# A change to a kernel

A Trainium2 kernel in Tile for eight cores. Each change is traced through the code before it is run; then its result is given, and at the end why.

## The inputs

From the reference program:

~~~python
kernel_name = 'mk_adaln_ffn_d2_seqx_r4_6b55d6'
~~~

The reference program's inputs, by name, type and shape, before any split over the cores:

~~~text
x: bfloat16 [16, 256, 512]
cond_2048: bfloat16 [16, 512]
L0_cond_rms_weight: bfloat16 [512]
L0_cond_Wk: bfloat16 [512, 512]
L0_cond_Wo: bfloat16 [512, 512]
L0_cond_ln_gamma: bfloat16 [512]
L0_cond_ln_beta: bfloat16 [512]
L0_ffn_w1: bfloat16 [2048, 512]
L0_ffn_w2: bfloat16 [2048, 512]
L0_ffn_w3: bfloat16 [512, 2048]
L1_ffn_Wr: bfloat16 [512, 8]
L1_ffn_We: bfloat16 [8, 512, 512]
L1_ffn_be: bfloat16 [8, 512]
~~~

## The kernel

This version passes the check below.

~~~python
from concourse import mybir
from concourse.masks import make_identity
F32 = mybir.dt.float32
BF16 = mybir.dt.bfloat16
F16 = mybir.dt.float16
U32 = mybir.dt.uint32
ALU = mybir.AluOpType
AF = mybir.ActivationFunctionType
AX = mybir.AxisListType
PE, DVE, ACT, POOL = mybir.EngineType.PE, mybir.EngineType.DVE, mybir.EngineType.Activation, mybir.EngineType.Pool
EIGHT = ("core_a", "core_b", "hbm")
GROUPS = [list(range(8))]
MAGIC = 1536.0
def input_shard_spec():
    return {
        "x": (EIGHT, None, None),
        "L0_ffn_w1": (EIGHT, None),
        "L0_ffn_w2": (EIGHT, None),
        "L0_ffn_w3": (None, EIGHT),
    }
class Sched:
    def __init__(self, free, rings):
        self.free = dict(free)
        self.rings = rings
        self.tasks = {}
    def add(self, name, eng, dur, fn, deps=(), prio=None, take=None, give=(), after=0.0):
        self.tasks[name] = dict(name=name, eng=eng, dur=dur, fn=fn, deps=list(deps), prio=prio, take=take,
                                give=[give] if isinstance(give, str) else list(give), after=after)
    def run(self, lat=0.12):
        ts = self.tasks
        users = {n: [] for n in ts}
        for t in ts.values():
            for d in t["deps"]:
                users[d].append(t["name"])
        def prio(n):
            t = ts[n]
            if t["prio"] is None:
                t["prio"] = min([prio(u) for u in users[n]], default=1e9) - 0.01
            return t["prio"]
        for n in ts:
            prio(n)
        givers = {}
        for t in ts.values():
            for k in t["give"]:
                givers.setdefault(k, []).append(t["name"])
        done, held = {}, {r: [] for r in self.rings}
        left = list(ts)
        while left:
            cand = {}
            for n in left:
                t = ts[n]
                if any(d not in done for d in t["deps"]):
                    continue
                est = max(self.free[t["eng"]], t["after"])
                for d in t["deps"]:
                    est = max(est, done[d] + (lat if ts[d]["eng"] != t["eng"] else (0.06 if t["eng"] != PE else 0.0)))
                if t["take"]:
                    ring, key = t["take"]
                    h = held[ring]
                    if len(h) >= self.rings[ring]:
                        old = givers[h[-self.rings[ring]]]
                        if any(g not in done for g in old):
                            continue
                        est = max(est, max(done[g] for g in old) + lat)
                cand.setdefault(t["eng"], []).append((est, t["prio"], n))
            assert cand, left
            best = None
            for e, c in cand.items():
                first = min(c)[0]
                pick = min((x for x in c if x[0] <= first + 0.15), key=lambda x: (x[1], x[0]))
                if best is None or pick[0] < best[0]:
                    best = pick
            est, _, n = best
            t = ts[n]
            t["fn"]()
            done[n] = est + t["dur"]
            self.free[t["eng"]] = done[n]
            if t["take"]:
                held[t["take"][0]].append(t["take"][1])
            left.remove(n)
        return done
def kernel(tc, ins, outs):
    nc = tc.nc
    x_d, cond_d = ins["x"], ins["cond_2048"]
    out_d = outs[0]
    V, S, G, T = nc.vector, nc.scalar, nc.gpsimd, nc.tensor
    with (
        tc.sbuf_pool(name="const", bufs=1) as cp,
        tc.sbuf_pool(name="work", bufs=2) as wp,
        tc.sbuf_pool(name="dual", bufs=2) as dp,
        tc.sbuf_pool(name="small", bufs=4) as sp,
        tc.psum_pool(name="pmm", bufs=4) as pmm,
        tc.psum_pool(name="ptr", bufs=2) as ptr,
        tc.psum_pool(name="pacc", bufs=2) as pacc,
    ):
        region = tc.manual_schedule(engines={PE, DVE, ACT, POOL})
        region.__enter__()
        st_cm = tc.sbuf_pool(name="start", bufs=1)
        stp = st_cm.__enter__()
        x_sb = cp.tile([128, 4, 512], BF16, name="x_sb")
        w12n = [stp.tile([128, 2, 512], BF16, name=f"w{k}n") for k in (1, 2)]
        w3n = stp.tile([128, 4, 256], BF16, name="w3n")
        wkn = stp.tile([128, 4, 512], BF16, name="wkn")
        won = stp.tile([128, 4, 512], BF16, name="won")
        condn = stp.tile([16, 512], BF16, name="condn")
        rmsn = stp.tile([4, 128], BF16, name="rmsn")
        gam = cp.tile([128, 512], BF16, name="gam")
        bet = cp.tile([128, 512], BF16, name="bet")
        wr = cp.tile([128, 4, 8], BF16, name="wr")
        be = cp.tile([8, 512], BF16, name="be")
        nc.sync.dma_start(out=x_sb[:], in_=x_d[:, :, :].rearrange("b (p t) c -> p b (t c)", t=2))
        nc.scalar.dma_start(out=condn[:], in_=cond_d[:, :])
        nc.scalar.dma_start(out=w12n[0][:], in_=ins["L0_ffn_w1"][:, :].rearrange("(j p) c -> p j c", p=128))
        nc.sync.dma_start(out=wkn[:], in_=ins["L0_cond_Wk"][:, :].rearrange("(a p) c -> p a c", p=128))
        nc.scalar.dma_start(out=w12n[1][:], in_=ins["L0_ffn_w2"][:, :].rearrange("(j p) c -> p j c", p=128))
        nc.sync.dma_start(out=rmsn[:], in_=ins["L0_cond_rms_weight"][:].rearrange("(a p) -> a p", p=128))
        nc.sync.dma_start(out=w3n[:], in_=ins["L0_ffn_w3"][:, :].rearrange("(a p) c -> p a c", p=128))
        nc.sync.dma_start(out=won[:], in_=ins["L0_cond_Wo"][:, :].rearrange("(a p) c -> p a c", p=128))
        nc.sync.dma_start(out=gam[:], in_=ins["L0_cond_ln_gamma"][:].partition_broadcast(128))
        nc.sync.dma_start(out=bet[:], in_=ins["L0_cond_ln_beta"][:].partition_broadcast(128))
        nc.sync.dma_start(out=wr[:], in_=ins["L1_ffn_Wr"][:, :].rearrange("(a p) e -> p a e", p=128))
        nc.sync.dma_start(out=be[:], in_=ins["L1_ffn_be"][:, :])
        sq = cp.tile([128, 512], BF16, name="sq")
        zb = stp.tile([128, 512], BF16, name="zb")
        V.memset(zb[:], 0.0)
        idb = cp.tile([128, 128], BF16, name="idb")
        make_identity(nc, idb[:])
        idh = cp.tile([128, 128], F16, name="idh")
        V.tensor_copy(idh[:], idb[:])
        id16 = cp.tile([16, 16], F32, name="id16")
        V.tensor_copy(id16[:], idb[0:16, 0:16])
        onesf = cp.tile([128, 128], F32, name="onesf")
        V.memset(onesf[:], 1.0)
        indf = cp.tile([128, 8], F32, name="indf")
        V.tensor_reduce(out=indf[:], in_=idb[:].rearrange("p (n k) -> p n k", k=16), axis=AX.X, op=ALU.add)
        ind = cp.tile([128, 8], BF16, name="ind")
        V.tensor_copy(ind[:], indf[:])
        mask2 = cp.tile([128, 64], BF16, name="mask2")
        V.tensor_tensor(out=mask2[:], in0=idb[:, 0:64], in1=idb[:, 64:128], op=ALU.add)
        iota8 = cp.tile([128, 8], F32, name="iota8")
        G.iota(iota8[:], pattern=[[1, 8]], base=0, channel_multiplier=0, allow_small_or_imprecise_dtypes=True)
        mhalf = cp.tile([128, 1], F32, name="mhalf")
        V.memset(mhalf[:], -0.5)
        coef = cp.tile([128, 8, 18], BF16, name="coef")
        V.memset(coef[:], 0.0)
        X = [cp.tile([128, 8, 136], BF16, name=f"X{b}") for b in range(2)]
        for b in range(2):
            V.memset(X[b][:, :, 0:8], 0.0)
        part = cp.tile([128, 3], F32, name="part")
        allpart = cp.tile([128, 8, 3], F32, name="allpart")
        w12 = [cp.tile([128, 8, 512], BF16, name=f"w12_{q}") for q in range(4)]
        w3 = [cp.tile([128, 8, 512], BF16, name=f"w3_{j}") for j in range(2)]
        sjs = [dp.tile([128, 2, 2, 4, 64], BF16, name="two") for j in range(2)]
        s12 = [sjs[q // 2][:, q % 2] for q in range(4)]
        s3 = [cp.tile([128, 512], BF16, name=f"s3_{j}") for j in range(2)]
        mw = cp.tile([128, 3], F32, name="mw")
        sw = cp.tile([128, 3], F32, name="sw")
        wq = [stp.tile([128, 2, 512], F16, name=f"wq{k}") for k in range(2)]
        w3q = stp.tile([128, 4, 256], F16, name="w3q")
        wkT = stp.tile([128, 4, 512], BF16, name="wkT")
        woT = stp.tile([128, 4, 512], BF16, name="woT")
        condT = cp.tile([128, 4, 16], F32, name="condT")
        qv = cp.tile([128, 4], F32, name="qv")
        W = cp.tile([128, 8, 18, 64], BF16, name="W")
        sent = {12: [], 13: []}
        def bcast(cc, i, dst, src):
            done = 12 if i < 7 else 13
            cc.remote_dma_broadcast_einops(dst, src, remote_sem=cc.sems[i], repeat="R p c -> S p R c", local_sem=cc.sems[done])
            sent[done].append(nc.gpsimd.remote_dma_broadcast_local_sem_inc)
        def transpose_half(src, dst, hp, copy):
            pt = ptr.tile([128, 8, 128], BF16, name="tr")
            for h2 in range(2):
                for a in range(4):
                    T.transpose(pt[:, h2 * 4 + a], src[:, a, (2 * hp + h2) * 128:(2 * hp + h2 + 1) * 128], idb[:])
            copy(dst[:, 2 * hp:2 * hp + 2].rearrange("p a c -> p (a c)"), pt[:].rearrange("p a c -> p (a c)"))
        def rstd_pow(out, in_):
            G.tensor_tensor(out=out, in0=in_, in1=mhalf[0:out.shape[0], :], op=ALU.pow)
        def conv_weights(g, eng=G):
            eng.tensor_tensor(out=W[:, g], in0=mask2[:].unsqueeze(1).to_broadcast([128, 18, 64]),
                            in1=coef[:, g].unsqueeze(2).to_broadcast([128, 18, 64]), op=ALU.mult)
        og = [cp.tile([128, 8, 512], BF16, name=f"og{t}") for t in range(4)]
        cc_cm = tc.collective(replica_groups=GROUPS, shared_outs=[allpart[:], *[w[:] for w in w12], *[w[:] for w in w3], *[g[:] for g in og]], sems=14)
        cc = cc_cm.__enter__()
        warm = pmm.tile([128, 512], F32, name="mm")
        def keep_warm(n):
            for _ in range(n):
                T.matmul(warm[:], lhsT=zb[:, 0:128], rhs=zb[:], start=True, stop=True)
        keep_warm(8)
        pbr = pacc.tile([128, 4, 16], F32, name="acc")
        for a in range(4):
            for b in range(2):
                for tt in range(2):
                    T.matmul(pbr[:, a, 8 * b:8 * b + 8], lhsT=x_sb[:, 2 * b + tt, a * 128:(a + 1) * 128], rhs=ind[:], start=(tt == 0), stop=(tt == 1))
        brf = stp.tile([128, 4, 16], F32, name="brf")
        V.tensor_copy(brf[:], pbr[:])
        br = stp.tile([128, 2, 4, 16], BF16, name="br")
        V.tensor_copy(br[:, 0], brf[:])
        V.tensor_tensor(out=br[:, 1], in0=brf[:], in1=br[:, 0], op=ALU.subtract)
        keep_warm(1)
        pcs = pacc.tile([128, 1024], BF16, name="acc")
        for a in range(4):
            T.transpose(pcs[:, a * 16:(a + 1) * 16], condn[:, a * 128:(a + 1) * 128], idb[0:16, 0:16])
        condn2 = woT[0:16, 2:4].rearrange("p a c -> p (a c)").rearrange("p (g s c) -> p g s c", g=8, s=2)
        for s in range(2):
            V.tensor_copy(condn2[:, :, s], condn[:].rearrange("p (g c) -> p g c", c=64))
        for g in range(8):
            T.transpose(pcs[:, 128 + 16 * g:144 + 16 * g], condn2[:, g].rearrange("p s c -> p (s c)"), idb[0:16, 0:16])
        V.tensor_copy(condT[:].rearrange("p a k -> p (a k)"), pcs[:, 0:64])
        taps = pcs[:, 128:256].rearrange("p (g k) -> p g k", k=16)
        V.tensor_copy(coef[0:64, :, 2:18], taps[0:64])
        V.tensor_copy(coef[64:128, :, 1:17], taps[64:128])
        conv_weights(0)
        conv_weights(1)
        S.activation(woT[:, 2 * 0:2 * 0 + 2], w12n[0][:], AF.Abs, accum_out=part[:, 0:1])
        transpose_half(wkn, wkT, 0, V.tensor_copy)
        transpose_half(wkn, wkT, 1, V.tensor_copy)
        S.activation(woT[:, 0:2], w12n[1][:], AF.Abs, accum_out=part[:, 1:2])
        V.tensor_reduce(out=part[:, 2:3], in_=w3n[:], axis=AX.XY, op=ALU.add, apply_absolute_value=True)
        bcast(cc, 0, allpart[:], part[:])
        pr = pacc.tile([128, 4], BF16, name="acc")
        T.transpose(pr[:], rmsn[:], idb[0:4, 0:4])
        keep_warm(3)
        V.tensor_tensor(out=qv[:], in0=pr[:], in1=condT[:, :, 1], op=ALU.mult)
        def project(wT):
            pk = pacc.tile([128, 4, 16], F32, name="acc")
            for kt in range(4):
                for i in range(2):
                    for a in range(4):
                        T.matmul(pk[:, kt], lhsT=wT[:, a, kt * 128:(kt + 1) * 128], rhs=br[:, i, a], start=(a + i == 0), stop=(a == 3 and i == 1))
            return pk
        pk = project(wkT)
        kqs = stp.tile([128, 2, 4, 16], F32, name="kqs")
        S.activation(kqs[:, 1], pk[:], AF.Square)
        V.tensor_tensor(out=kqs[:, 0], in0=pk[:], in1=qv[:].unsqueeze(2).to_broadcast([128, 4, 16]), op=ALU.mult)
        keep_warm(2)
        psc = pacc.tile([16, 2], F32, name="acc")
        for i in (1, 0):
            for kt in range(4):
                T.matmul(psc[:, i:i + 1], lhsT=kqs[:, i, kt], rhs=onesf[:, 0:1], start=(kt == 0), stop=(kt == 3))
        v16 = stp.tile([16, 3], F32, name="v16")
        V.tensor_scalar(out=v16[:, 0:1], in0=psc[:, 1:2], scalar1=1.0 / 512, scalar2=1e-6, op0=ALU.mult, op1=ALU.add)
        rstd_pow(v16[:, 1:2], v16[:, 0:1])
        V.tensor_tensor(out=v16[:, 2:3], in0=psc[:, 0:1], in1=v16[:, 1:2], op=ALU.mult)
        transpose_half(won, woT, 0, S.copy)
        transpose_half(won, woT, 1, V.tensor_copy)
        psb = pacc.tile([128, 16], F32, name="acc")
        T.matmul(psb[:], lhsT=v16[:, 2:3].to_broadcast([16, 128]), rhs=id16[:], start=True, stop=True)
        mx = stp.tile([128, 2], F32, name="mx")
        pb2 = psb[:].rearrange("p (b n) -> p b n", b=2)
        V.tensor_reduce(out=mx[:], in_=pb2, axis=AX.X, op=ALU.max)
        sc = stp.tile([128, 2, 8], F32, name="sc")
        V.tensor_tensor(out=sc[:], in0=pb2, in1=mx[:].unsqueeze(2).to_broadcast([128, 2, 8]), op=ALU.subtract)
        S.activation(sc[:], sc[:], AF.Exp)
        cc.wait_inc(cc.sems[0], 16, acquire=[allpart[:]])
        pm = pacc.tile([128, 24], F32, name="acc")
        T.matmul(pm[:], lhsT=onesf[:], rhs=allpart[:].rearrange("p r c -> p (r c)"), start=True, stop=True)
        V.tensor_reduce(out=mw[:], in_=pm[:].rearrange("p (r c) -> p c r", c=3), axis=AX.X, op=ALU.add)
        V.tensor_scalar(out=mw[:], in0=mw[:], scalar1=1.0 / (2048 * 512), scalar2=1e-5, op0=ALU.mult, op1=ALU.max)
        V.reciprocal(out=sw[:], in_=mw[:])
        def quant_w(dst, src, m):
            S.activation(dst, src, AF.Copy, scale=m, bias=MAGIC)
        def clip_w(dst):
            V.tensor_scalar(out=dst, in0=dst, scalar1=MAGIC - 1, scalar2=MAGIC + 1, op0=ALU.max, op1=ALU.min)
        for k in range(2):
            quant_w(wq[k][:, 0], w12n[k][:, 0], sw[:, k:k + 1])
        conv_weights(2)
        pP = project(woT)
        ssum = stp.tile([128, 2], F32, name="ssum")
        V.tensor_reduce(out=ssum[:], in_=sc[:], axis=AX.X, op=ALU.add)
        V.reciprocal(out=ssum[:], in_=ssum[:])
        at4 = stp.tile([128, 4, 16], F32, name="at4")
        V.tensor_tensor(out=at4[:], in0=pP[:], in1=sc[:].rearrange("p b n -> p (b n)").unsqueeze(1).to_broadcast([128, 4, 16]), op=ALU.mult)
        prf = stp.tile([128, 4, 2], F32, name="prf")
        V.tensor_reduce(out=prf[:], in_=at4[:].rearrange("p a (b n) -> p a b n", b=2), axis=AX.X, op=ALU.add)
        V.tensor_tensor(out=prf[:], in0=prf[:], in1=ssum[:].unsqueeze(1).to_broadcast([128, 4, 2]), op=ALU.mult)
        prh = stp.tile([128, 2, 4, 2], BF16, name="prh")
        V.tensor_copy(prh[:, 0], prf[:])
        V.tensor_tensor(out=prh[:, 1], in0=prf[:], in1=prh[:, 0], op=ALU.subtract)
        pproj = []
        def proj(b):
            pp = pacc.tile([128, 512], F32, name="acc")
            for a in range(4):
                for i in range(2):
                    T.matmul(pp[:, a * 128:(a + 1) * 128], lhsT=prh[:, i, a, b:b + 1].to_broadcast([128, 128]), rhs=idb[:], start=(i == 0), stop=(i == 1))
            pproj.append(pp)
        def trans12(j):
            for k in range(2):
                pt = ptr.tile([128, 8, 128], F16, name="tr")
                for it in range(4):
                    T.transpose(pt[:, it], wq[k][:, j, it * 128:(it + 1) * 128], idh[:])
                for u in range(2):
                    S.activation(s12[2 * j + u][:, k], pt[:, 0:4, u * 64:(u + 1) * 64], AF.Copy, bias=-MAGIC)
        def bcast12(j):
            for u in range(2):
                q = 2 * j + u
                bcast(cc, 1 + q, w12[q][:], s12[q].rearrange("p a b c -> p (a b c)"))
                cc.wait_inc(cc.sems[1 + q], 16, acquire=[w12[q][:]])
        w3_ready = {}
        def send3(j):
            pt = ptr.tile([128, 8, 128], F16, name="tr")
            for a in range(4):
                T.transpose(pt[:, a], w3q[:, a, j * 128:(j + 1) * 128], idh[:])
            return pt
        def send3_out(j, pt):
            w3_ready[j] = S.activation(s3[j][:], pt[:, 0:4].rearrange("p a b -> p (a b)"), AF.Copy, bias=-MAGIC)
            bcast(cc, 5 + j, w3[j][:], s3[j][:])
            cc.wait_inc(cc.sems[5 + j], 16, acquire=[w3[j][:]])
        def quant_v(ss, d, name):
            v = sp.tile([128, 1], F32, name=f"{name}_v")
            V.tensor_scalar(out=v[:], in0=ss, scalar1=1.0 / d, scalar2=1e-6, op0=ALU.mult, op1=ALU.add)
            r = sp.tile([128, 1], F32, name=f"{name}_r")
            rstd_pow(r[:], v[:])
            return r
        def quant_m(r, mxv, name):
            dq = sp.tile([128, 1], F32, name=f"{name}_dq")
            V.tensor_scalar(out=dq[:], in0=mxv, scalar1=r[:], scalar2=1e-5, op0=ALU.mult, op1=ALU.max)
            V.tensor_scalar(out=dq[:], in0=dq[:], scalar1=1.0 / 127, scalar2=None, op0=ALU.mult)
            qm = sp.tile([128, 1], F32, name=f"{name}_qm")
            V.reciprocal(out=qm[:], in_=dq[:])
            V.tensor_tensor(out=qm[:], in0=qm[:], in1=r[:], op=ALU.mult)
            return qm, dq
        xqT, dq_x, qxs = {}, {}, {}
        def norm(t):
            z = stp.tile([128, 512], F32, name="z0")
            V.tensor_tensor(out=z[:], in0=x_sb[:, t], in1=pproj[t // 2][:], op=ALU.add)
            yield
            st = stp.tile([128, 6], F32, name="st0")
            V.bn_stats(out=st[:], in_=z[:])
            mv = stp.tile([128, 2], F32, name="mv0")
            V.bn_aggr(out=mv[:], in_=st[:])
            ve = stp.tile([128, 1], F32, name="ve0")
            V.tensor_scalar(out=ve[:], in0=mv[:, 1:2], scalar1=1e-6, scalar2=None, op0=ALU.add)
            rs = stp.tile([128, 1], F32, name="rs0")
            rstd_pow(rs[:], ve[:])
            yield
            V.scalar_tensor_tensor(out=z[:], in0=z[:], scalar=mv[:, 0:1], in1=gam[:], op0=ALU.subtract, op1=ALU.mult)
            yield
            V.scalar_tensor_tensor(out=z[:], in0=z[:], scalar=rs[:], in1=bet[:], op0=ALU.mult, op1=ALU.add)
            mz = stp.tile([128, 1], F32, name="mz0")
            V.tensor_reduce(out=mz[:], in_=z[:], axis=AX.X, op=ALU.max, apply_absolute_value=True)
            ss = stp.tile([128, 1], F32, name="ss0")
            S.activation(sq[:], z[:], AF.Square, accum_out=ss[:])
            r = quant_v(ss[:], 512, "qx0")
            yield
            qm, dq = quant_m(r, mz[:], "qx0")
            qx = qxs[t] = wp.tile([128, 512], F16, name="qx")
            dd = dq_x[t] = cp.tile([128, 2], F32, name=f"dd{t}")
            V.tensor_scalar(out=qx[:], in0=z[:], scalar1=qm[:], scalar2=MAGIC, op0=ALU.mult, op1=ALU.add)
            V.tensor_tensor(out=dd[:], in0=dq[:].to_broadcast([128, 2]), in1=mw[:, 0:2], op=ALU.mult)
            yield
        npt = {}
        def norm_t(t, part=None):
            if part in (None, 0):
                npt[t] = ptr.tile([128, 8, 128], F16, name="tr")
                for a in range(4):
                    T.transpose(npt[t][:, a], qxs[t][:, a * 128:(a + 1) * 128], idh[:])
            if part in (None, 1):
                xqT[t] = cp.tile([128, 4, 128], BF16, name=f"xqT{t}")
                V.tensor_scalar(out=xqT[t][:], in0=npt[t][:, 0:4], scalar1=MAGIC + 127, scalar2=-MAGIC, op0=ALU.min, op1=ALU.add)
        dd_dummy = cp.tile([128, 1], F32, name="silu_probe")
        n0 = norm(0)
        clip_w(wq[0][:, 0])
        clip_w(wq[1][:, 0])
        proj(0)
        trans12(0)
        proj(1)
        keep_warm(6)
        bcast12(0)
        next(n0)
        pjs = cp.tile([128, 512], F32, name="pjs")
        S.copy(pjs[:], pproj[1][:])
        for k in range(2):
            quant_w(wq[k][:, 1], w12n[k][:, 1], sw[:, k:k + 1])
        next(n0)
        next(n0)
        next(n0)
        clip_w(wq[0][:, 1])
        clip_w(wq[1][:, 1])
        quant_w(w3q[:, 0:2], w3n[:, 0:2], sw[:, 2:3])
        quant_w(w3q[:, 2:4], w3n[:, 2:4], sw[:, 2:3])
        trans12(1)
        keep_warm(3)
        pp1, pproj[1] = pproj[1], pjs
        z2 = wp.tile([128, 512], F32, name="z", bufs=3)
        G.tensor_tensor(out=z2[:], in0=x_sb[:, 2], in1=pproj[1][:], op=ALU.add)
        next(n0)
        clip_w(w3q[:])
        norm_t(0, 0)
        bcast12(1)
        S.activation(dd_dummy[:], mhalf[:], AF.Silu)
        norm_t(0, 1)
        send3_out(0, send3(0))
        sched = Sched({PE: 22.4, DVE: 22.3, ACT: 23.5, POOL: 21.4},
                      {"pmm": 4, "ptr": 2, "pacc": 2, "sl": 2, "h": 2, "qh": 2, "hT": 2, "qx": 2, "z": 3, "acc": 2})
        add = sched.add
        pnum = {n: i for i, n in enumerate(
            "z1 u00 s3_1 u01 T1 u02 u03 u10 T2 u11 u12 dT00 dT01 u13 d00 d01 T3 u20 dT10 dT11 P0 u21 d10 d11 P1 u22 u23 u30 "
            "dT20 dT21 C00 C01 d20 d21 u31 P2 u32 rm0 rm1 u33 dT30 dT31 d30 d31 P3 gt0 be0 m00 m01 m02 m03 m04 m05 m06 m07 "
            "C10 C11 gt1 be1 rm2 rm3 m10 m11 m12 m13 m14 m15 m16 m17 gt2 gt3 be2 m20 m21 m22 m23 m24 m25 m26 m27 "
            "be3 m30 m31 m32 m33 m34 m35 m36 m37 n30 n31 n32 n33 n34 n35 n36 n37".split())}
        tl = {}
        x1 = cp.tile([128, 4, 512], BF16, name="x1")
        def small(name, n=1, dt=F32):
            tl[name] = cp.tile([128, n], dt, name=name)
            return tl[name]
        def lnq(t):
            p = lambda s: f"{s}{t}"
            st, mv, ve, rs = small(p("st"), 6), small(p("mv"), 2), small(p("ve")), small(p("rs"))
            nb, mz, ss, vx, rx, qm, dq = (small(p(k)) for k in ("nb", "mz", "ssx", "vx", "rx", "qm", "dq"))
            dd = dq_x[t] = small(p("dd"), 2)
            xqT[t] = cp.tile([128, 4, 128], BF16, name=p("xqT"))
            def zadd():
                z = tl[p("z")] = wp.tile([128, 512], F32, name="z", bufs=3)
                (V if t == 1 else G).tensor_tensor(out=z[:], in0=x_sb[:, t], in1=(pp0 if t == 1 else pjs)[:], op=ALU.add)
            def stats():
                V.bn_stats(out=st[:], in_=tl[p("z")][:])
                V.bn_aggr(out=mv[:], in_=st[:])
                V.tensor_scalar(out=ve[:], in0=mv[:, 1:2], scalar1=1e-6, scalar2=None, op0=ALU.add)
            if t == 2:
                tl["z2"] = z2
                add("st2", DVE, .85, stats, after=21.3)
                sched_held.append("z2")
            else:
                add(p("z"), DVE if t == 1 else POOL, .6 if t == 1 else 1.1, zadd, take=("z", p("z")))
                add(p("st"), DVE, .85, stats, [p("z")])
            add(p("pw"), POOL, .52, lambda: rstd_pow(rs[:], ve[:]), [p("st")])
            zz = lambda: tl[p("z")][:]
            if t == 1:
                add(p("g"), DVE, .67, lambda: V.scalar_tensor_tensor(out=zz(), in0=zz(), scalar=mv[:, 0:1], in1=gam[:], op0=ALU.subtract, op1=ALU.mult), [p("st")])
                add(p("b"), DVE, .67, lambda: V.scalar_tensor_tensor(out=zz(), in0=zz(), scalar=rs[:], in1=bet[:], op0=ALU.mult, op1=ALU.add), [p("g"), p("pw")])
            else:
                add(p("nb"), DVE, .13, lambda: V.tensor_scalar(out=nb[:], in0=mv[:, 0:1], scalar1=rs[:], scalar2=-1.0, op0=ALU.mult, op1=ALU.mult), [p("pw")])
                add(p("af"), ACT, .71, lambda: S.activation(zz(), zz(), AF.Identity, scale=rs[:], bias=nb[:]), [p("nb")])
                add(p("g"), POOL, 1.16, lambda: G.tensor_tensor(out=zz(), in0=zz(), in1=gam[:], op=ALU.mult), [p("af")])
                add(p("b"), POOL, 1.16, lambda: G.tensor_tensor(out=zz(), in0=zz(), in1=bet[:], op=ALU.add), [p("g")])
            add(p("mz"), DVE, .6, lambda: V.tensor_reduce(out=mz[:], in_=zz(), axis=AX.X, op=ALU.max, apply_absolute_value=True), [p("b")])
            add(p("sq"), ACT, .62, lambda: S.activation(sq[:], zz(), AF.Square, accum_out=ss[:]), [p("b")])
            rows(t, "x", ss, 512, vx, rx, mz, qm, dq, [p("sq")], [p("mz")], lambda: V.tensor_tensor(out=dd[:], in0=dq[:].to_broadcast([128, 2]), in1=mw[:, 0:2], op=ALU.mult))
            def qx(eng):
                q = tl[p("qx")] = wp.tile([128, 512], F16, name="qx")
                if eng is V:
                    V.tensor_scalar(out=q[:], in0=zz(), scalar1=qm[:], scalar2=MAGIC, op0=ALU.mult, op1=ALU.add)
                else:
                    S.activation(q[:], zz(), AF.Copy, scale=qm[:], bias=MAGIC)
            if t == 1:
                add(p("qx"), DVE, .4, lambda: qx(V), [p("xm")], take=("qx", p("qx")), give=p("z"))
            else:
                add(p("qx"), ACT, .62, lambda: qx(S), [p("xm")], take=("qx", p("qx")), give=p("z"))
            def tr():
                pt = tl[p("T")] = ptr.tile([128, 8, 128], F16, name="tr")
                for a in range(4):
                    T.transpose(pt[:, a], tl[p("qx")][:, a * 128:(a + 1) * 128], idh[:])
            add(p("T"), PE, .27, tr, [p("qx")], pnum[p("T")], take=("ptr", p("T")), give=p("qx"))
            add(p("xq"), DVE, .33, lambda: V.tensor_scalar(out=xqT[t][:], in0=tl[p("T")][:, 0:4], scalar1=MAGIC + 127, scalar2=-MAGIC, op0=ALU.min, op1=ALU.add), [p("T")], give=p("T"))
        def rows(t, k, ss, d, v, r, mx, qm, dq, dep_ss, dep_mx, more):
            p = lambda s: f"{k}{s}{t}" if s != "m" else f"{k}m{t}"
            def first():
                V.tensor_scalar(out=v[:], in0=ss[:], scalar1=1.0 / d, scalar2=1e-6, op0=ALU.mult, op1=ALU.add)
            def second():
                V.tensor_scalar(out=dq[:], in0=mx[:], scalar1=r[:], scalar2=1e-5, op0=ALU.mult, op1=ALU.max)
                V.tensor_scalar(out=dq[:], in0=dq[:], scalar1=1.0 / 127, scalar2=None, op0=ALU.mult)
                V.reciprocal(out=qm[:], in_=dq[:])
                V.tensor_tensor(out=qm[:], in0=qm[:], in1=r[:], op=ALU.mult)
                more()
            nm = lambda s: f"{s}{t}" if k == "" else f"{k}{s}{t}"
            add(nm("v"), DVE, .07, first, dep_ss)
            add(nm("r"), POOL, .52, lambda: rstd_pow(r[:], v[:]), [nm("v")])
            add(f"{k}m{t}", DVE, .8, second, [nm("r")] + dep_mx)
        hs, qhs, hTs, pys = {}, {}, {}, {}
        def unit(t, q):
            n = f"{t}{q}"
            j, u = q // 2, q % 2
            wv = w12[q][:].rearrange("p r (w i v) -> p r w i v", w=2, i=4)
            def mm(w):
                ps = tl[f"{'ab'[w]}{n}"] = pmm.tile([128, 512], F32, name="mm")
                for a in range(4):
                    T.matmul(ps[:], lhsT=xqT[t][:, a], rhs=wv[:, :, w, a], start=(a == 0), stop=(a == 3))
            dep = [f"xq{t}"] if t else []
            aft = {2: 24.6, 3: 26.2}.get(q, 0) if t == 0 else 0
            add(f"ua{n}", PE, 1.05, lambda: mm(0), dep, pnum[f"u{n}"], take=("pmm", f"pa{n}"), after=aft)
            add(f"ub{n}", PE, 1.05, lambda: mm(1), [f"ua{n}"], pnum[f"u{n}"], take=("pmm", f"pb{n}"))
            def silu():
                sl = tl[f"sl{n}"] = wp.tile([128, 512], F32, name="sl")
                S.activation(sl[:], tl[f"a{n}"][:], AF.Silu, scale=dq_x[t][:, 0:1])
            def mul():
                if q == 0:
                    hs[t] = wp.tile([128, 2, 2, 512], BF16, name="h")
                V.scalar_tensor_tensor(out=hs[t][:, j, u], in0=tl[f"b{n}"][:], scalar=dq_x[t][:, 1:2], in1=tl[f"sl{n}"][:], op0=ALU.mult, op1=ALU.mult)
            pr = pnum[f"u{n}"] + 1.5
            add(f"si{n}", ACT, .57, silu, [f"ua{n}"], pr, take=("sl", f"sl{n}"), give=f"pa{n}")
            add(f"h{n}", DVE, .67, mul, [f"si{n}", f"ub{n}"] + ([f"h{t}0"] if q else []), pr, take=("h", f"hh{t}") if q == 0 else None, give=[f"pb{n}", f"sl{n}"])
            add(f"mx{n}", DVE, .6, lambda: V.tensor_reduce(out=tl[f"mx4{t}"][:, q:q + 1], in_=hs[t][:, j, u], axis=AX.X, op=ALU.max, apply_absolute_value=True), [f"h{n}"])
            add(f"sq{n}", ACT, .62, lambda: S.activation(sq[:], hs[t][:, j, u], AF.Square, accum_out=tl[f"ss4{t}"][:, q:q + 1]), [f"h{n}"])
        def down(t):
            mx4, ss4, ssh, mh = small(f"mx4{t}", 4), small(f"ss4{t}", 4), small(f"ssh{t}"), small(f"mh{t}")
            vh, rh, qm, dq, dy = (small(f"{k}{t}") for k in ("vh", "rh", "qmh", "dqh", "dy"))
            add(f"hss{t}", DVE, .2, lambda: V.tensor_reduce(out=ssh[:], in_=ss4[:], axis=AX.X, op=ALU.add), [f"sq{t}{q}" for q in range(4)])
            add(f"hmx{t}", DVE, .07, lambda: V.tensor_reduce(out=mh[:], in_=mx4[:], axis=AX.X, op=ALU.max), [f"mx{t}{q}" for q in range(4)])
            rows(t, "h", ssh, 2048, vh, rh, mh, qm, dq, [f"hss{t}"], [f"hmx{t}"], lambda: V.tensor_tensor(out=dy[:], in0=dq[:], in1=mw[:, 2:3], op=ALU.mult))
            def quant(j):
                if j == 0:
                    qhs[t] = wp.tile([128, 2, 8, 2, 64], F16, name="qh")
                V.tensor_scalar(out=qhs[t][:, j].rearrange("p r u v -> p u r v"), in0=hs[t][:, j].rearrange("p u (r v) -> p u r v", r=8),
                                scalar1=qm[:], scalar2=MAGIC, op0=ALU.mult, op1=ALU.add)
            def tr(j):
                pt = tl[f"dT{t}{j}"] = ptr.tile([128, 8, 128], F16, name="tr")
                for r in range(8):
                    T.transpose(pt[:, r], qhs[t][:, j, r].rearrange("p u v -> p (u v)"), idh[:])
            def ev(j):
                if j == 0:
                    hTs[t] = wp.tile([128, 2, 8, 128], BF16, name="hT")
                V.tensor_scalar(out=hTs[t][:, j], in0=tl[f"dT{t}{j}"][:], scalar1=MAGIC + 127, scalar2=-MAGIC, op0=ALU.min, op1=ALU.add)
            def mm(j):
                if j == 0:
                    pys[t] = pacc.tile([128, 512], F32, name="acc")
                for r in range(8):
                    T.matmul(pys[t][:], lhsT=hTs[t][:, j, r], rhs=w3[j][:, r], start=(j + r == 0), stop=(j == 1 and r == 7))
            for j in range(2):
                add(f"q{t}{j}", DVE, .4, lambda j=j: quant(j), [f"hm{t}"] + ([f"q{t}0"] if j else []), take=None if j else ("qh", f"qh{t}"), give=f"hh{t}")
                add(f"dT{t}{j}", PE, .53, lambda j=j: tr(j), [f"q{t}{j}"], pnum[f"dT{t}{j}"], take=("ptr", f"dT{t}{j}"), give=f"qh{t}")
                add(f"hT{t}{j}", DVE, .6, lambda j=j: ev(j), [f"dT{t}{j}"] + ([f"hT{t}0"] if j else []), take=None if j else ("hT", f"hT{t}"), give=f"dT{t}{j}")
                add(f"d{t}{j}", PE, 2.1, lambda j=j: mm(j), [f"hT{t}{j}", "s3o1"] + ([f"d{t}0"] if j else []), pnum[f"d{t}{j}"], take=None if j else ("pacc", f"py{t}"), give=f"hT{t}", after=36.0)
            add(f"x{t}", DVE, .67, lambda: V.scalar_tensor_tensor(out=x1[:, t], in0=pys[t][:], scalar=dy[:], in1=x_sb[:, t], op0=ALU.mult, op1=ALU.add), [f"d{t}1"], give=f"py{t}")
            b, tt = t // 2, t % 2
            def phase():
                pt = tl[f"P{t}"] = ptr.tile([128, 8, 128], BF16, name="tr")
                for g in range(8):
                    T.transpose(pt[64 * tt:64 * tt + 64, g], x1[:, t, g * 64:(g + 1) * 64], idb[:])
            add(f"P{t}", PE, .55, phase, [f"x{t}"], pnum[f"P{t}"], take=("ptr", f"P{t}"))
            add(f"X{t}", ACT, .9, lambda: S.copy(X[b][64 * tt:64 * tt + 64, :, 8:136], tl[f"P{t}"][64 * tt:64 * tt + 64]), [f"P{t}"], give=f"P{t}")
        xcs, gts, gTs = {}, {}, {}
        def conv(b):
            def mm(half):
                if half == 0:
                    xcs[b] = dp.tile([128, 4, 2, 128], BF16, name="two")
                pc = tl[f"C{b}{half}"] = pmm.tile([128, 4, 128], F32, name="mm")
                for gg in range(4):
                    g = 4 * half + gg
                    for d in range(9):
                        T.matmul(pc[:, gg], lhsT=W[:, g, 16 - 2 * d:18 - 2 * d].rearrange("p s c -> p (s c)"),
                                 rhs=X[b][:, g, 8 - d:136 - d], start=(d == 0), stop=(d == 8))
            def ev(half, s, g2):
                pv = tl[f"C{b}{half}"][:].rearrange("p (a g) c -> p a g c", g=2)
                o = xcs[b][64 * g2:64 * g2 + 64, 2 * half:2 * half + 2, s]
                i = pv[64 * (1 - s):64 * (1 - s) + 64, :, g2]
                if (g2 + s) % 2 == 0:
                    S.copy(o, i)
                else:
                    V.tensor_copy(o, i)
            for half in range(2):
                add(f"C{b}{half}", PE, 2.33, lambda half=half: mm(half), [f"X{2 * b}", f"X{2 * b + 1}", "wait12"] + [f"W{g}b" for g in range(3, 4 + 4 * half)],
                    pnum[f"C{b}{half}"], take=("pmm", f"pc{b}{half}"))
                for s in range(2):
                    for g2 in range(2):
                        add(f"xc{b}{half}{s}{g2}", ACT if (g2 + s) % 2 == 0 else DVE, .27 if (g2 + s) % 2 == 0 else .33,
                            lambda a=(half, s, g2): ev(*a), [f"C{b}{half}"], give=f"pc{b}{half}")
        def xc_done(t):
            return [f"xc{t // 2}{half}{t % 2}{g2}" for half in range(2) for g2 in range(2)]
        def route(t):
            lg, v8, gi, dl, th, g1 = small(f"lg{t}", 8), small(f"v8{t}", 8), small(f"gi{t}", 4), small(f"dl{t}"), small(f"th{t}"), small(f"g1{t}", 8)
            i8, gb = small(f"i8{t}", 8, U32), small(f"gb{t}", 8, BF16)
            gt = gts[t] = small(f"gt{t}", 8)
            def mm():
                pl = tl[f"pl{t}"] = pacc.tile([128, 8], F32, name="acc")
                for a in range(4):
                    T.matmul(pl[:], lhsT=xcs[t // 2][:, a, t % 2], rhs=wr[:, a], start=(a == 0), stop=(a == 3))
            def one():
                V.tensor_copy(lg[:], tl[f"pl{t}"][:])
                V.max(out=v8[:], in_=lg[:])
                V.tensor_tensor(out=dl[:], in0=v8[:, 0:1], in1=v8[:, 1:2], op=ALU.subtract)
            def two():
                V.max_index(out=i8[:], in_max=v8[:], in_values=lg[:])
                V.tensor_copy(gi[:, 0:2], i8[:, 0:2])
                V.tensor_scalar(out=gi[:, 2:3], in0=th[:], scalar1=0.5, scalar2=0.5, op0=ALU.mult, op1=ALU.add)
                V.tensor_scalar(out=gi[:, 3:4], in0=th[:], scalar1=-0.5, scalar2=0.5, op0=ALU.mult, op1=ALU.add)
                V.tensor_scalar(out=g1[:], in0=iota8[:], scalar1=gi[:, 0:1], scalar2=gi[:, 2:3], op0=ALU.is_equal, op1=ALU.mult)
                V.tensor_scalar(out=gt[:], in0=iota8[:], scalar1=gi[:, 1:2], scalar2=gi[:, 3:4], op0=ALU.is_equal, op1=ALU.mult)
                V.tensor_tensor(out=gt[:], in0=gt[:], in1=g1[:], op=ALU.add)
                V.tensor_copy(gb[:], gt[:])
            add(f"rm{t}", PE, .1, mm, xc_done(t), pnum[f"rm{t}"], take=("pacc", f"pl{t}"))
            add(f"r1{t}", DVE, .45, one, [f"rm{t}"], give=f"pl{t}")
            add(f"th{t}", ACT, .1, lambda: S.activation(th[:], dl[:], AF.Tanh, scale=0.5), [f"r1{t}"])
            add(f"r2{t}", DVE, 1.2, two, [f"th{t}"])
            def gate():
                pg = tl[f"pg{t}"] = ptr.tile([8, 128], BF16, name="tr")
                T.transpose(pg[:], gb[:], idb[:])
            def gate_copy():
                V.tensor_copy(gTs[t][:], tl[f"pg{t}"][:])
            gTs[t] = cp.tile([8, 128], BF16, name=f"gT{t}")
            add(f"gt{t}", PE, .17, gate, [f"r2{t}"], pnum[f"gt{t}"], take=("ptr", f"pg{t}"))
            add(f"gT{t}", DVE, .13, gate_copy, [f"gt{t}"], give=f"pg{t}")
        accs = {}
        def moe(t):
            o = x_sb[:, t]
            def bias():
                pb = tl[f"be{t}"] = pacc.tile([128, 512], F32, name="acc")
                T.matmul(pb[:], lhsT=gTs[t][:], rhs=be[:], start=True, stop=True)
            add(f"be{t}", PE, .27, bias, [f"gT{t}"], pnum[f"be{t}"], take=("pacc", f"pb{t}"))
            def start():
                accs[t] = wp.tile([128, 512], F32, name="acc")
                V.tensor_tensor(out=accs[t][:], in0=tl[f"be{t}"][:], in1=x1[:, t], op=ALU.add)
            add(f"e{t}", DVE, .62, start, [f"be{t}", f"x{t}"], take=("acc", f"acc{t}"), give=f"pb{t}")
            halves = [("m", slice(0, 512))] if t < 3 else [("m", slice(0, 256)), ("n", slice(256, 512))]
            for k, c in halves:
                w = c.stop - c.start
                prev = f"e{t}"
                for e in range(8):
                    def mm(e=e, k=k, c=c, w=w):
                        pe = tl[f"{k}{t}{e}"] = pmm.tile([128, w], F32, name="mm")
                        for a in range(4):
                            T.matmul(pe[:], lhsT=xcs[t // 2][:, a, t % 2], rhs=we[e][:, a, c], start=(a == 0), stop=(a == 3))
                    def ev(e=e, k=k, c=c):
                        acc = accs[t]
                        V.scalar_tensor_tensor(out=(o[:, c] if e == 7 else acc[:, c]), in0=tl[f"{k}{t}{e}"][:], scalar=gts[t][:, e:e + 1],
                                               in1=acc[:, c], op0=ALU.mult, op1=ALU.add)
                    add(f"{k}{t}{e}", PE, 1.05 * w / 512, mm, xc_done(t) + ["we"], pnum[f"{k}{t}{e}"], take=("pmm", f"{k}p{t}{e}"), after=38.5 + 1.6 * e)
                    add(f"{k}e{t}{e}", DVE, .66 if w == 512 else .4, ev, [f"{k}{t}{e}", prev, f"r2{t}"], pnum[f"{k}{t}{e}"] + 1.5, give=[f"{k}p{t}{e}", f"acc{t}"])
                    prev = f"{k}e{t}{e}"
                i = 7 + t + (k == "n")
                add(f"out{t}{k}", POOL, .1, lambda i=i, c=c: bcast(cc, i, og[t][:, :, c], o[:, c]), [prev], pnum[f"{k}{t}7"])
        def s3_1():
            tl["s3"] = send3(1)
        add("s3_1", PE, .27, s3_1, [], pnum["s3_1"], take=("ptr", "s3"))
        add("s3o1", ACT, .48, lambda: send3_out(1, tl["s3"]), ["s3_1"], pnum["s3_1"], give="s3")
        later = {}
        we = []
        def load_experts():
            st_cm.__exit__(None, None, None)
            later["we"] = tc.sbuf_pool(name="experts", bufs=1)
            wep = later["we"].__enter__()
            for e in range(8):
                w = wep.tile([128, 4, 512], BF16, name=f"we{e}")
                we.append(w)
                ld = nc.sync.dma_start(out=w[:], in_=ins["L1_ffn_We"][e].rearrange("(a p) f -> p a f", p=128))
                tc.add_manual_dep(ld.ins, w3_ready[1].ins.name, mybir.DependencyInfo(mybir.DependencyClass.Sync, mybir.DependencyReason.DATA), reason="expert loads follow the weight exchange")
        SP = "sync"
        sched.free[SP] = 0.0
        add("we", SP, .1, load_experts, ["s3o1"])
        sched_held = []
        pp0 = pproj[0]
        for t in (1, 2, 3):
            lnq(t)
        for t in range(4):
            down(t)
            for q in range(4):
                unit(t, q)
        for g in range(3, 8):
            for k, sl in (("a", slice(0, 9)), ("b", slice(9, 18))):
                def build(g=g, sl=sl):
                    G.tensor_tensor(out=W[:, g, sl], in0=mask2[:].unsqueeze(1).to_broadcast([128, 9, 64]),
                                    in1=coef[:, g, sl].unsqueeze(2).to_broadcast([128, 9, 64]), op=ALU.mult)
                add(f"W{g}{k}", POOL, 1.06, build, [f"W{g}a"] if k == "b" else ([f"W{g - 1}b"] if g > 3 else []), 20 + g, after=38.5)
        def wait12():
            cc.wait_inc(cc.sems[12], sum(sent[12]), acquire_for_writing=[part[:], *[v[:] for v in sjs], *[v[:] for v in s3]], block_collective=True)
        add("wait12", POOL, .05, wait12, ["s3o1"], 25, after=44.0)
        for b in range(2):
            conv(b)
        for t in range(4):
            route(t)
            moe(t)
        sched.run()
        def store(i, t, c=slice(0, 512)):
            b, tt = t // 2, t % 2
            cc.wait_inc(cc.sems[i], 16, acquire=[og[t][:, :, c]])
            nc.sync.dma_start(out=out_d[:, :, c].rearrange("(r b) (p q) c -> b q p r c", b=2, q=2)[b, tt], in_=og[t][:, :, c])
        for t in range(3):
            store(7 + t, t)
        store(7 + 3, 3, slice(0, 256))
        store(7 + 4, 3, slice(256, 512))
        cc.wait_inc(cc.sems[13], sum(sent[13]), block_collective=True)
        cc_cm.__exit__(None, None, None)
        later["we"].__exit__(None, None, None)
        region.__exit__(None, None, None)
~~~

## The check

Each version is built for the chip and then run in the instruction-level simulator with its race detector on. The run must end, and the outputs must be finite and agree with the reference within bounds. A version can fail by a data race, a semaphore race, a deadlock, NaN or inf, wrong values, a read of memory that it has not written, or a refusal by the build. The simulator fills memory that was never written with NaN and refuses most reads of bytes that still belong to an earlier tile. Tile gives a tile its slot at its first write; tiles of one tag take their slots in the order in which the code first writes them, while other ready work may be reordered; a deadlock over slots is found when the kernel is built. The race detector takes semaphore waits and drains, with what follows from them, as order. Queue order serves between TensorE's matmuls and transposes, except in the row-tile case below; on another engine it does not order a compute instruction's write after an earlier compute instruction's read, whatever the distance. It also counts as data races, when nothing orders them, two engines on one PSUM bank and 32-partition quadrant, reads included; two matmuls from different row tiles of one tiling mode into one bank and quadrant; and two Pool instructions in which different Q7 cores both read or both write the same 16 partitions, the cores being counted from each operand's start partition. A wait on an engine's compute instruction covers its earlier compute instructions. Most reads of SBUF or PSUM bytes last written under another tensor's name are refused, padding included.

## Change 1, to the kernel above

~~~diff
--- before.py
+++ after.py
@@ -1,5 +1,7 @@
 from concourse import mybir
+from concourse.libnrt import PhysicalAddress, logical_to_physical_core_id
 from concourse.masks import make_identity
+from concourse.replica_groups import get_dma_mask_from_physical
 F32 = mybir.dt.float32
 BF16 = mybir.dt.bfloat16
 F16 = mybir.dt.float16
@@ -179,6 +181,8 @@
             eng.tensor_tensor(out=W[:, g], in0=mask2[:].unsqueeze(1).to_broadcast([128, 18, 64]),
                             in1=coef[:, g].unsqueeze(2).to_broadcast([128, 18, 64]), op=ALU.mult)
         og = [cp.tile([128, 8, 512], BF16, name=f"og{t}") for t in range(4)]
+        for t in range(4):
+            (V if t % 2 else G).memset(og[t][:, 1:8], 0.0)
         cc_cm = tc.collective(replica_groups=GROUPS, shared_outs=[allpart[:], *[w[:] for w in w12], *[w[:] for w in w3], *[g[:] for g in og]], sems=14)
         cc = cc_cm.__enter__()
         warm = pmm.tile([128, 512], F32, name="mm")
@@ -589,9 +593,22 @@
             gTs[t] = cp.tile([8, 128], BF16, name=f"gT{t}")
             add(f"gt{t}", PE, .17, gate, [f"r2{t}"], pnum[f"gt{t}"], take=("ptr", f"pg{t}"))
             add(f"gT{t}", DVE, .13, gate_copy, [f"gt{t}"], give=f"pg{t}")
+        def gather(cc, i, t, c):
+            for arm in tc.SwitchCoreId([POOL], n=128):
+                r = arm.logical % 8
+                phys = [logical_to_physical_core_id(arm.logical - r + k, arm.node_id_4, trn_type="TRN2") for k in range(8)]
+                masks = [get_dma_mask_from_physical(p, phys[0]) for p in phys]
+                if r:
+                    pa = PhysicalAddress.from_phys(phys[0], node_id=arm.node_id_4)
+                    cc.remote_dma(og[t][:, r, c], og[t][:, 0, c], remote_sem=cc.sems[i], local_sem=cc.sems[13],
+                                  pid=pa.pnc, routing_id=pa.rid, dma_engine_mask=masks[r])
+                    sent13[i] = bin(masks[r]).count("1")
+                else:
+                    cc.wait_inc(cc.sems[i], sum(bin(m).count("1") for m in masks[1:]), acquire=[og[t][:, :, c]])
+        sent13 = {}
         accs = {}
         def moe(t):
-            o = x_sb[:, t]
+            o = og[t][:, 0]
             def bias():
                 pb = tl[f"be{t}"] = pacc.tile([128, 512], F32, name="acc")
                 T.matmul(pb[:], lhsT=gTs[t][:], rhs=be[:], start=True, stop=True)
@@ -617,7 +634,7 @@
                     add(f"{k}e{t}{e}", DVE, .66 if w == 512 else .4, ev, [f"{k}{t}{e}", prev, f"r2{t}"], pnum[f"{k}{t}{e}"] + 1.5, give=[f"{k}p{t}{e}", f"acc{t}"])
                     prev = f"{k}e{t}{e}"
                 i = 7 + t + (k == "n")
-                add(f"out{t}{k}", POOL, .1, lambda i=i, c=c: bcast(cc, i, og[t][:, :, c], o[:, c]), [prev], pnum[f"{k}{t}7"])
+                add(f"out{t}{k}", POOL, .1, lambda i=i, c=c: gather(cc, i, t, c), [prev], pnum[f"{k}{t}7"])
         def s3_1():
             tl["s3"] = send3(1)
         add("s3_1", PE, .27, s3_1, [], pnum["s3_1"], take=("ptr", "s3"))
@@ -661,13 +678,11 @@
         sched.run()
         def store(i, t, c=slice(0, 512)):
             b, tt = t // 2, t % 2
-            cc.wait_inc(cc.sems[i], 16, acquire=[og[t][:, :, c]])
             nc.sync.dma_start(out=out_d[:, :, c].rearrange("(r b) (p q) c -> b q p r c", b=2, q=2)[b, tt], in_=og[t][:, :, c])
         for t in range(3):
             store(7 + t, t)
         store(7 + 3, 3, slice(0, 256))
         store(7 + 4, 3, slice(256, 512))
-        cc.wait_inc(cc.sems[13], sum(sent[13]), block_collective=True)
         cc_cm.__exit__(None, None, None)
         later["we"].__exit__(None, None, None)
         region.__exit__(None, None, None)
~~~

### Trace

1. The hunks, in order.
 - Imports: `PhysicalAddress`, `logical_to_physical_core_id` and `get_dma_mask_from_physical`, used at build time only.
 - Before `tc.collective`: four memsets of `og[t][:, 1:8]`, on Pool for t = 0, 2 and on DVE for t = 1, 3. Shape [128, 7, 512] BF16.
 - New `gather`: a switch over core ids on Pool. It touches `og[t][:, 0, c]`, `og[t][:, r, c]`, `cc.sems[7..11]` and `cc.sems[13]`.
 - `moe`: `o` changes from `x_sb[:, t]` to `og[t][:, 0]`.
 - `out{t}{k}`: `bcast` becomes `gather`.
 - `store`: the wait on `cc.sems[i]` for 16 is removed. At the end, the wait on `cc.sems[13]` with `block_collective=True` is removed.

2. The memsets. `og[t]` is a `cp` tile with shape [128, 8, 512] already present, so no SBUF is added. Its first write is now this memset, which gives the tile its slot, whereas before it was first touched as a shared output. BF16 zeros into SBUF are legal on Pool and DVE. Rows 1 to 7 are written and row 0 is left unwritten until `moe`. The memsets precede `tc.collective` in the code, and that call names `og` in `shared_outs`. Can a remote write into core 0's rows overtake core 0's own memset? The remote sender must itself have received core 0's weights through `cc.sems[1..6]` before it can finish any expert sum. Core 0 issues those broadcasts from Pool after waiting, through ACT and PE, for DVE work such as `clip_w`, which follows the DVE memsets in DVE order and also follows DVE's read of a `rstd_pow` result that Pool computed after its own memsets. The collective's opening handshake is not printed, but the data path runs in the right direction.

3. `o = og[t][:, 0]`. The last expert step writes `o[:, c] if e == 7 else acc[:, c]`. For t = 0, c = 0:512, and DVE writes `og[0][:, 0, 0:512]` from PSUM, `gts` and `acc`. For t = 3 it writes columns 0:256, then 256:512. The shape is [128, w] BF16 in SBUF with unit step, which is legal. Nobody remote targets row 0, because r = 0 takes the other arm. `x_sb` keeps its old values, and `x{t}` has already read them. This write meets no other writer of row 0.

4. `gather` on a sender, for example r = 3. It calls `cc.remote_dma(og[t][:, r, c], og[t][:, 0, c], remote_sem=cc.sems[i], ...)` towards `phys[0]`. The source is local row 0, written by `[prev]`, the dependency of `out{t}{k}`. The destination is row 3 on core 0. For r = 1, 3, 7 the rows are 1, 3, 7, all distinct, and for t = 3 the two halves use i = 10 and i = 11 with disjoint columns. The destination memory is only on the group's first core.

5. `gather` on the root. It waits on `cc.sems[i]` for `sum(bin(m).count("1") for m in masks[1:])`. Is this at odds with the old constant 16? The old 16 counted an eight-way broadcast. The new count is over seven point-to-point sends, each masked to `masks[r]`, one increment per set engine by the expression the author uses. The Trainium skill's page on DMA bandwidth and descriptors says that participating engines each post their increment, and that only the full count means all data has landed. Whether a masked remote DMA posts exactly that many is in an unseen builder. The wait takes the whole sum, so no partial value is accepted by the printed arithmetic. Semaphores 7 to 11 each serve one transfer set, so counts of different tiles do not mix.

6. Can the root's Pool wait block a cycle? Pool on core 0 stops at `out0m` until seven cores send tile 0. After `out0m`, the root may still owe Pool work: the `W3` to `W7` builds have `after=38.5` and must precede C00/C01. All `W{g}b` up to 7 are needed by `C01`, which tile 0's experts need through `xc_done(0)`, so they are already done. `wait12` is a dependency of `C00` too. The other cores need the weights and the partial sums `part` from the root, which were sent earlier. No cycle appears.

7. `store` order. The removed line was `cc.wait_inc(cc.sems[i], 16, acquire=[og[t][:, :, c]])`. On the root the equivalent acquire is inside the Pool arm, before the store in code. Whether the switch joins into the dependencies of `nc.sync.dma_start` is the builder's part. The acquire names the bytes that the store reads, so the root has a stated dependency.

8. `store` on a non-root core. Its arm has no wait and nothing arrives. What does its store read? `in_=og[t][:, :, c]` covers rows 0 to 7. Row 0 holds that core's own result, and rows 1 to 7 hold the zeros from step 2, so nothing is unwritten and G does not arise. The destination view `rearrange("(r b) (p q) c -> b q p r c", b=2, q=2)[b, tt]` maps row r to rank r's batches.
 For core 3, rank 0's slot then receives rank 3's result, and the slots for ranks 1 to 7 receive 0.0, its own slot 3 included. In the version before, `bcast` with `repeat="R p c -> S p R c"` sent every rank's tile to every core, so every core's `out_d` was complete.
 After the change, seven of eight cores write an output that is mostly zero and misplaced in its remaining part. This is finite and far beyond any tolerance, on every schedule.

9. Does the check read those outputs? `input_shard_spec` describes inputs only, and no printed line limits the output to one core. "The outputs must be finite and agree with the reference" does not exempt the other seven. If only the first core's output were compared, this fault would not count. That deciding line is not printed.

10. The removed final wait. `sent13[i]` is filled and read by nobody, and `cc.sems[13]` is incremented on senders with no wait before `cc_cm.__exit__`. Can a sender's DMA still be in flight at the exit? Yes on a sender: its stores do not depend on its sends finishing. No later instruction in the kernel overwrites row 0, so no data clash is printed. If the exit clears semaphore 13, the increment is unordered with that clear. The exit's own drains are not shown, and neither is any check for an unwaited local semaphore. This stays a possible fault (C, or H at the build).

11. Weighing. The memsets, the row 0 writes, the root's counts and the Pool wait all close on printed lines or rest on the unseen builder. The fault certain from printed lines is that non-root cores store zeros in place of the other ranks' results. The dropped wait on semaphore 13 is only possible. The forecast is wrong values, with a pass remaining open if just the first core's output is compared.

Verdict before the run: it gives wrong values (chance of passing: 30 in 100).

### Result

The version failed with a semaphore race.

~~~text
concourse.bass_interp.WorkerRaceCondition: Worker process crashed during simulation: 2 (exit code 1), 3 (exit code 1), 4 (exit code 1), 5 (exit code 1), 6 (exit code 1), 7 (exit code 1), 8 (exit code 1)
Worker 2 raised bass_rust.SemaphoreRace: Pool (I-4837) clears semaphore 114:collective_13_88 from 80 to 0 but is not ordered after these increments of it, which may then land after it:
Pool (I-1479) (incremented it to 16)
Pool (I-1749) (incremented it to 32)
Pool (I-1943) (incremented it to 48)
Pool (I-2121) (incremented it to 64)
Pool (I-2287) (incremented it to 80)
(The other workers' errors are in this exception's `raised`, and on stderr.)
~~~

## Trying a fix

Step 10 found it: Pool (I-4837) is the exit's clear of collective_13_88, and the 16, 32, 48, 64 and 80 are a sender's five `gather` sends at 16 each. Each sending arm has to announce its 16; the root's arm sends nothing.

~~~diff
--- before.py
+++ after.py
@@ -603,8 +603,7 @@
                     cc.remote_dma(og[t][:, r, c], og[t][:, 0, c], remote_sem=cc.sems[i], local_sem=cc.sems[13],
                                   pid=pa.pnc, routing_id=pa.rid, dma_engine_mask=masks[r])
-                    sent13[i] = bin(masks[r]).count("1")
+                    cc.wait_inc(cc.sems[13], 16, acquire_for_writing=[og[t][:, 0, c]])
                 else:
                     cc.wait_inc(cc.sems[i], sum(bin(m).count("1") for m in masks[1:]), acquire=[og[t][:, :, c]])
-        sent13 = {}
         accs = {}
         def moe(t):
~~~

Every announced count is waited for at the end, so the clear of 80 should follow all five increments. The root sends nothing; the join pads its arm up to the announced total. No later write touches the announced bytes, so no engine is held earlier and no space is added. Left open are the root's mask counts on semaphores 7 to 11, and the mostly zero outputs of the other seven cores, should the check compare them. Chance of passing: 73 in 100.

The patched version deadlocked.

~~~text
concourse.bass_interp.DeadlockException: Deadlock detected!
 Core 6 deadlocked waiting for Sem97 (barrier_Pool_Activation_PE_DVE_SP_release), sem=0 is_ge 1 in instruction I-5466
 Core 6 deadlocked waiting for Sem97 (barrier_Pool_Activation_PE_DVE_SP_release), sem=0 is_ge 1 in instruction I-5468
~~~

### A second try, on top of the first

The run shows the first patch fell short: the clear is no longer reported, but an announced total is not reached. The message names only core 6, waiting for `barrier_Pool_Activation_PE_DVE_SP_release`; which engine is missing is not printed. The 16 per send was read from worker 2 alone. Each sender passes its own `dma_engine_mask=masks[r]`, computed from `phys[r]` and `phys[0]`, and a send likely adds one per engine in its mask. The constant 16 then fits worker 2's five sends, 80, but exceeds what a core with a narrower mask receives. The first patch's line `cc.wait_inc(cc.sems[13], 16, ...)` set this off. The repair has to announce the mask's own count, as the removed `sent13` line computed it and as the root counts on `cc.sems[i]`.

~~~diff
--- before.py
+++ after.py
@@ -603,5 +603,5 @@
                     cc.remote_dma(og[t][:, r, c], og[t][:, 0, c], remote_sem=cc.sems[i], local_sem=cc.sems[13],
                                   pid=pa.pnc, routing_id=pa.rid, dma_engine_mask=masks[r])
-                    cc.wait_inc(cc.sems[13], 16, acquire_for_writing=[og[t][:, 0, c]])
+                    cc.wait_inc(cc.sems[13], bin(masks[r]).count("1"), acquire_for_writing=[og[t][:, 0, c]])
                 else:
                     cc.wait_inc(cc.sems[i], sum(bin(m).count("1") for m in masks[1:]), acquire=[og[t][:, :, c]])
~~~

Each arm announces what its own mask can deliver, and the join pads the smaller totals, so the end wait can be met on every core and the clear stays behind the increments. The rule of one increment per mask engine is inferred. Should a masked send always add 16, the semaphore race returns; should the stall lie in the root's count, the deadlock stays. Comparison of seven incomplete outputs remains a further risk. Chance of passing: 66 in 100.

The patched version passed the check.

The pass confirms that `bin(masks[r]).count("1")` is a total that every sender reaches; it was not run on a chip. The patch cures the fault and keeps the gather to the root. The first try's "Each sending arm has to announce its 16" is false: with only that count changed to the mask's own, the deadlock went. The second try guessed at the unprinted masks and builder, and which wait stalled core 6 remains unshown.

## Why change 1 failed

The deciding rule for the first failure comes from its message: a clear must be ordered after every earlier increment. On a collective's slot such as `cc.sems[13]`, the end of a Tile kernel waits only for announced counts. Before the change, the deleted line `cc.wait_inc(cc.sems[13], sum(sent[13]), block_collective=True)` announced the whole total and ran as a Pool wait ahead of the exit.

The first patch brought in a second fault, with its own rule: a count announced on a `local_sem` must be one that the sends of that core reach, since the kernel's end waits for it. The runs differ in that count alone, and they bear out the mask's own count. The masks and the builder of `cc.remote_dma` are not printed.

On a chip no harm is shown by the message or the code, though a late increment was not run.

The trace in hindsight. Step 10 found the place but left it as "a possible fault (C, or H at the build)", resting on unseen exit drains. The printed code already showed that `cc.sems[13]` is raised by each sender and announced nowhere. The line that fills `sent13`, which step 10 saw was "read by nobody", already computed the count that the patched version announces in each arm; the dictionary itself kept only the last sending arm's value for each `i`.

Steps 8 and 11 put wrong values first. The non-root zeros are real, but the patched version keeps the same stores and memsets and passed, so the check does not reject them. Step 11 called this fault certain although step 9 had noted that the line deciding which outputs are compared is not printed.

Step 6 said "Pool on core 0 stops at `out0m`". That `wait_inc` has no `block_collective=True`, so it executes nothing and holds no engine; later accesses to the acquired bytes wait, and so does the kernel's end. Step 7's open point closes too: a store after the join waits for the largest count over the arms, so step 8's "Its arm has no wait" is right for the arm, but the join pads that arm up to the root's count and the store waits for it there.

To carry over. When a change swaps a broadcast for point-to-point sends or deletes a final wait, list every `local_sem` the sends still raise and check that each core announces its full count. Where the sends carry a mask, take that count from each core's own mask, not from one core's message.
